# A change to a kernel

A Trainium2 kernel in raw Bass. Each change is traced through the code before it is run; then its result is given, and at the end why.

## The inputs

From the reference program:

~~~python
kernel_name = 'mk_cond_resid_d4_seqx_r4_9d0153'
~~~

The reference program's inputs, by name, type and shape:

~~~text
x: float32 [32, 64, 1024]
itok_B_78_3631: int32 [32]
itok_B_0_15: int32 [32]
itok_B_1_14: int32 [32]
itok_B_2_6: int32 [32]
L0_cond_log_dt: float32 [64]
L0_cond_C: float32 [64, 64, 2]
L0_cond_log_A_real: float32 [64, 64]
L0_cond_A_imag: float32 [64, 64]
L0_cond_D: float32 [64]
L1_cond_weight: float32 [16, 1024, 1024]
L2_cond_weight: float32 [16, 1024, 1024]
L3_cond_W_gate: float32 [2752, 1024]
L3_cond_W_up: float32 [2752, 1024]
L3_cond_W_down: float32 [1024, 2752]
L3_cond_A_gate: float32 [1, 16, 16, 1024]
L3_cond_B_gate: float32 [1, 16, 2752, 16]
L3_cond_A_up: float32 [1, 16, 16, 1024]
L3_cond_B_up: float32 [1, 16, 2752, 16]
L3_cond_A_down: float32 [1, 16, 16, 2752]
L3_cond_B_down: float32 [1, 16, 1024, 16]
~~~

## The kernel

This version passes the check below. Parts that the changes do not touch are left out, as marked.

~~~python
import math
from contextlib import ExitStack
import concourse.bass as bass
from concourse import mybir
F32 = mybir.dt.float32
F32R = mybir.dt.float32r
I32 = mybir.dt.int32
ALU = mybir.AluOpType
ACT = mybir.ActivationFunctionType
P = 128
B, H, L = 32, 64, 1024
LT = L // P
ROWS = B * H
NS = 64
KB = 32
KPAD = P + L
CH = 8
NCHUNK = H // CH
AHEAD = 2
TG = 2
RING = 4
PAIRS = CH // TG
assert PAIRS == RING == 4
WC = 4
WK = LT // 2
WN = L // 2
NPICK = 16
STEPS = (B + NPICK) // 2
SPARE = 3
assert STEPS <= B
FF = 2752
FT = -(-FF // P)
HALF = FF % P
TILE = 512
NTILE = ROWS // TILE
TB = TILE // H
R = 16
NST = 2
SEQ = B // NST
GR = 4
GS = SEQ // GR
GC = GS * H
KH = LT // 2
OPS_AT = 32768
ROWS_AT = OPS_AT + (18 * TILE + TILE) * 4
SPLIT = 8
GATHERED = SEQ * 3 * 16
TURN = 4
# ... lines 49 to 54 stand in the diff
B11, T2, B21, T1, T3, T4, B22 = range(7)
K0, K1 = S3, S4
HI = [6, 0, 8, 1, 12, 10, 4]
LO = [7, 3, 9, 2, 13, 11, 5]
CHUNK_HI = [6, 8, 0, 2]
CHUNK_LO = [7, 9, 1, 3]
P1, P6, P2, L11, P5, P7, P4, L21, L22, P3, L12 = range(1, 12)
USED = (P1, P6, P2, P5, P7, P4, P3)
V_U2, V_G0, V_SILU0, V_U4, V_U3, V_UP1, V_UP0, V_ACT0, V_RANK1, V_G1, V_SILU1, V_ACT1 = range(1, 13)
BANK_A, BANK_B, BANK_C, BANK_D, BANK_E, BANK_F, BANK_AD = range(7)
RANK_BANK = (1, 2)
PLACE_BANK, PLACE_REST = (6, 1), (4, 0)
SPANS = ((0, 3 * H), (5 * H, 8 * H), (2 * H, 6 * H))
TERMS_AT = (0, 4 * H, 7 * H)
TERMS = 11 * H
WHOLE_SPANS = ((0, 4 * H), (4 * H, 8 * H), (2 * H, 6 * H))
RANK_ROWS = (((0, 0, 48), (48, 0, 48), (96, 0, 32)),
             ((0, 80, 48), (48, 80, 48), (96, 96, 32)),
             ((0, 48, 32), (32, 48, 32), (64, 32, 64)))
RANK_LOADS = 16 * sum(len(pieces) for pieces in RANK_ROWS)
CHOSEN = (((0, 0, 48), (48, 64, 48), (96, 0, 32)),
          ((0, 16, 48), (48, 80, 48), (96, 32, 32)),
          ((0, 48, 16), (16, 0, 16), (32, 112, 16), (48, 64, 16), (64, 32, 32), (96, 0, 32)))
assert GC == 4 * H and 2 * GC == TILE and TERMS_AT[2] + GC == TERMS
GROUPS = 5
DOWN = ("d1", "d5", "l11", "d2", "d6", "l21", "d4", "d7", "l12", "d3", "l22")
SIDES = {p: GROUPS if p[0] == "d" else 2 for p in DOWN}
ROWS_OF = {p: GROUPS if p[0] == "d" else 1 for p in DOWN}
SIDE_AT = {p: sum(SIDES[q] for q in DOWN[:i]) for i, p in enumerate(DOWN)}
ROW_AT = {p: sum(ROWS_OF[q] for q in DOWN[:i]) for i, p in enumerate(DOWN)}
NSIDE, NROW = sum(SIDES.values()), sum(ROWS_OF.values())
PANELS = [(p, g) for p in DOWN for g in range(SIDES[p])]
ROW_END = [SIDE_AT[p] + (g if p[0] == "d" else 1) for p in DOWN for g in range(ROWS_OF[p])]
SIDE_FROM = {"d1": (0, 0), "d5": (1, 0), "d6": (0, 0), "d2": (0, 1), "d7": (1, 1), "d4": (1, 1), "d3": (0, 1)}
ROW_FROM = {"d1": (0, 0), "d5": (0, 0), "d6": (1, 1), "d2": (0, 1), "d7": (0, 0), "d4": (0, 1), "d3": (1, 1)}
QUARTER = {"l11": (0, 0), "l12": (0, 1), "l21": (1, 0), "l22": (1, 1)}
SUMMED_SIDE = ("d5", "d6", "d7", "d3")
SUMMED_ROW = ("d5", "d6", "d4", "d7")
RAWS = 3
BANKS = {"d1": 0, "d5": 4, "d2": 0, "l11": 0, "d6": 4, "d4": 0, "l21": 0, "d7": 4, "d3": 0, "l12": 0, "l22": 4}
NSUM, NTAKE = 4 * GROUPS, 14
AFTER_SHORT = tuple(SIDE_AT[p] for p in ("d2", "d4", "d3"))
def at_step(st, u, e):
    return u * 11 + (st * 11 * FT + e)
def emptied(st, u, v):
    return u * 12 + (st * 12 * FT + v)
def strips_done(st, u):
    return u * STRIPS + st * FT * STRIPS
def sides(st, n):
    return st * NSIDE + n
def row_panels(st, k):
    return st * NROW + k
def landed_in(st, n, per):
    return st * ((per + RAWS - 1 - n % RAWS) // RAWS) + n // RAWS + 1
def cut_count(st, u, i):
    return u * 7 + (st * 7 * FT + i + 1)
def ranks_in(st, u):
    return u * RANK_LOADS + (st * FT * RANK_LOADS + RANK_LOADS)
def acts_out(st, u):
    return u * 32 + (st * (FT + 1) * 32 + 32)
PI = float.fromhex("0x1.921fb4p+1")
TWO_PI = 2 * math.pi
TWO_PI_1 = 6.28125
TWO_PI_2 = TWO_PI - TWO_PI_1
LN2_1 = 0.693359375
LN2_2 = math.log(2) - LN2_1
MAGIC = 1.5 * 2 ** 23
def build(nc, ins, out):
    with ExitStack() as ctx:
        sem = lambda name: ctx.enter_context(nc.semaphore(name))
        def sb(stack, name, shape, dt=F32):
            return stack.enter_context(nc.sbuf_tensor(name, shape, dt))
        kpad = nc.dram_tensor("kpad", [H, KPAD], F32).ap()
        xs = nc.dram_tensor("kept_rows", [P, B, LT, H], F32).ap()
        acts = nc.dram_tensor("kept_acts", [NST, 2, FT, P, TILE], F32).ap()
        lora_a = nc.dram_tensor("picked_a", [NST, GR, P, 2, GS, LT * R], F32).ap()
        lora_ad = nc.dram_tensor("picked_ad", [NST, P, SEQ, FT, R], F32).ap()
        lora_b = nc.dram_tensor("picked_b", [NST, FT, P, 2, 2 * P], F32).ap()
        lora_bd = nc.dram_tensor("picked_bd", [NST, 2, 2, HALF, LT, P], F32).ap()
        Xs = ExitStack()
        X = sb(Xs, "X", [P, B + SPARE, LT, H])
        region = nc.sbuf_base
        REGION = 100 * 1024
        with ExitStack() as s:
            toep = sb(s, "toep", [P, RING, TG, L])
            u = sb(s, "u", [P, RING, TG, LT, B])
            urev = sb(s, "urev", [P, RING, TG, LT, B])
# ... lines 142 to 216 left out
        with placed(OPS_AT) as s:
# ... lines 218 to 222 left out
            rows = [sb(s, f"rows{k}", [P, KH, TILE], F32R) for k in range(14)]
# ... lines 224 to 279 left out
        ps = ctx.enter_context(nc.psum_tensor("ps", [P, 8, 512], F32))
# ... lines 281 to 293 left out
        u_in = [sem(f"u_in{i}") for i in range(RING)]
        toep_in = [sem(f"toep_in{i}") for i in range(RING)]
# ... lines 296 to 386 left out
        def bank(i):
            return ps[:, i, :]
        @block.sync
        def _(sp):
# ... lines 391 to 399 left out
            def load_toeplitz(g, i):
                base = kpad[bass.ds(g * TG, TG), 1:1 + L]
                src = bass.AP(tensor=base.tensor, offset=base.offset, ap=[[1, P], [KPAD, TG], [1, L]])
                sp.dma_start(toep[:, i], src).then_inc(toep_in[i], 16)
            def load_first_toeplitz():
                for e in range(TG):
                    base = kpad[e:e + 1, 1:1 + L]
                    src = bass.AP(tensor=base.tensor, offset=base.offset, ap=[[1, P], [KPAD, 1], [1, L]])
                    sp.dma_start(toep[:, 0, e:e + 1], src).then_inc(first_toep if e == 0 else toep_in[0], 16)
            def reload(c, k):
                q = c * PAIRS + k
                sp.wait_ge(conv_done, q - (RING - 1))
                if k == PAIRS:
                    sp.wait_ge(k_out, c * 16 + 32)
                load_toeplitz(q, k % RING)
                sp.wait_ge(x1_done, q - (RING - 1))
                load_inputs(q, k % RING)
            for q in range(RING):
# ... lines 418 to 426 left out
            for q in range(1, RING):
                load_toeplitz(q, q)
            with sp.Fori(0, NCHUNK - 1) as c:
                for k in range(PAIRS):
                    reload(c, RING + k)
            for k in range(RING, PAIRS):
# ... lines 433 to 463 left out
            def first_loads():
# ... lines 465 to 478 left out
                for k in range(2):
                    part = slice(k * SEQ, (k + 1) * SEQ)
# ... lines 481 to 503 left out
            def store_acts(st, u):
                rows = HALF if isinstance(u, int) and u == 0 else P
                for j, (act_, ready) in enumerate(((s0, V_ACT0), (s1, V_ACT1))):
                    sp.wait_ge(evict, emptied(st, u, ready))
                    sp.dma_start(acts[st, j, bass.ds(u, 1), 0:rows].rearrange("a p w -> (a p) w"),
                                 act_[0:rows]).then_inc(act_out, 16)
# ... lines 510 to 524 left out
            def load_side(st, n):
# ... lines 526 to 540 left out
                mine = slice(half * TILE, (half + 1) * TILE)
# ... lines 542 to 629 left out
            end = (NST - 1) * NTAKE
            sp.wait_ge(half_taken, 1)
            sp.dma_start(out[NTILE - 1, :, :, 0:2], resid[1][:, :, 0:2]).then_inc(last_out, 16)
            for ready, o in ((10, 2), (12, 4), (14, 6)):
                mine = slice(o, o + 2)
                sp.wait_ge(taken, end + ready)
# ... lines 636 to 638 left out
        def _(pool):
# ... lines 640 to 657 left out
            def gather_inner(st, s, units=slice(0, FT)):
# ... lines 659 to 663 left out
                ranks = slice(units.start * R, units.stop * R)
                pool.dma_start(lora_ad[st, :, s, units].rearrange("p u r -> p (u r)"),
                               ins["lora_ad"][one, :, ranks].rearrange("a p w -> (a p) w")).then_inc(landed(st, units), 16)
            def gather_outer(st, s, units=slice(0, FT)):
                one = picked(st, s)
                g, rows = s // GS, slice(s % GS * R, (s % GS + 1) * R)
                mine = slice(s % TB * R, (s % TB + 1) * R)
                pool.dma_start(lora_b[st, units, mine, s // TB],
                               ins["lora_b"][one, units].rearrange("a u r w -> (a u) r w")).then_inc(landed(st, units), 16)
                if units.stop == FT:
                    pool.dma_start(lora_bd[st, g // 2, g % 2, rows].rearrange("r o w -> r (o w)"),
# ... lines 675 to 679 left out
            def store(st, ready, j, half):
                pool.wait_ge(taken, st * NTAKE + ready)
                mine = slice(4 * half, 4 * half + 4)
                pool.dma_start(out[2 * st + j, :, :, mine], resid[j][:, :, mine]).then_inc(y_out, 16)
            def load_residual(tile):
                pool.wait_ge(x_saved[tile // 2], 16)
                for part in range(4):
                    mine = slice(2 * part, 2 * part + 2)
# ... lines 688 to 695 left out
            def down_loads(st):
                for ended, tile, part in ((4, 0, None), (7, 1, None), (9, None, 0), (11, None, 1), (13, None, 2), (16, None, 3)):
                    if part is not None and st:
                        continue
# ... lines 700 to 704 left out
            for s in range(SEQ // 2):
                gather_inner(0, s, slice(0, SPLIT))
# ... lines 707 to 724 left out
            for s in range(SEQ // 2, SEQ):
                gather_inner(0, s, slice(0, SPLIT))
            for s in range(SEQ):
                pool.wait_ge(conv_done, 2 * s + 1)
                gather_outer(0, s, slice(0, SPLIT))
# ... lines 730 to 750 left out
            for s in range(SEQ):
                gather_inner(0, s, slice(SPLIT, FT))
                gather_outer(0, s, slice(SPLIT, FT))
# ... lines 754 to 769 left out
        def _(act):
# ... lines 771 to 780 left out
            def kernel_out(c):
# ... lines 782 to 784 left out
                nc.scalar.activation(ksb[:], ps[0:KB, KBANK, 0:CH * KB].rearrange("a (c b) -> a c b", c=CH),
# ... lines 786 to 805 left out
            def step_rows_hi(seqs, g, half):
                act.wait_ge(chunk_done, g * WC + (2 * half + 2))
                mine = slice(half * WK, (half + 1) * WK)
# ... lines 809 to 860 left out
            def operand_hi(i, src):
                copy(rows[HI[i]][:], src).then_inc(bop_hi, 1)
            def rows_hi_of(i, j, half):
                copy(by_rows(rows[HI[i]][:]), rows_in(0, j, half)).then_inc(bop_hi, 1)
            def blocks_hi_of(i, j, half):
                for k in range(KH):
                    b0 = j * TB
                    copy(rows[HI[i]][:, k].rearrange("p (b h) -> p b h", h=H),
# ... lines 869 to 874 left out
            def projection_hi(st, g, half):
# ... lines 876 to 883 left out
                mine = slice(half * KH, (half + 1) * KH)
# ... lines 885 to 901 left out
            def ranks_placed(st, j):
                act.wait_ge(placed_done, st * 2 + j + 1)
                ends = 3 * H
                copy(tm[:, j, :, 0:2 * TERMS_AT[1]].rearrange("p c (k w) -> p c k w", k=2)[:, :, :, 0:ends],
                     ps[:, PLACE_BANK[j]:PLACE_BANK[j] + 2, 0:2 * ends].rearrange("p c (k w) -> p c k w", k=2))
# ... lines 907 to 918 left out
            def hi(st, u, i):
# ... lines 920 to 923 left out
                else:
                    k = (S1, S2, S3, S4).index(i)
                    first = isinstance(u, int) and u == 1
                    act.wait_ge(sums, u * 4 + (st * 4 * (FT - 1) - 4 + ((1, 2, 3, 4) if first else (1, 3, 2, 4))[k]))
# ... lines 928 to 1035 left out
            def first_carry(st):
# ... lines 1037 to 1039 left out
                copy(carry, ps[:, 0:4]).then_inc(carried, 1)
# ... lines 1041 to 1134 left out
        def _(dve):
# ... lines 1136 to 1155 left out
            V.memset(tick[:, 0:1], 0.0).then_inc(conv_free, RING)
# ... lines 1157 to 1213 left out
            def add_conv(c, i):
# ... lines 1215 to 1217 left out
                V.tensor_tensor(out=mi, in0=bank(i % RING).rearrange("p (e w) -> p e w", e=2),
                                in1=lmask[:].rearrange("p l b -> p (l b)").unsqueeze(1)
                                .to_broadcast([P, 2, LT * B]), op=ALU.mult).then_inc(conv_free, 1)
                dve.wait_ge(conv_free, q + (RING + 1))
                V.tensor_tensor(out=X[:, 0:B].rearrange("p b l h -> p h l b")[:, bass.ds(c * CH + 2 * i, 2)],
                                in0=masked[:, i % 2], in1=u[:, i % RING],
# ... lines 1224 to 1237 left out
            half, whole = ex[:, 10:12], ex[:, 4:6]
# ... lines 1239 to 1247 left out
            turn_op(V.tensor_scalar(whole, half, 1 / TWO_PI, None, ALU.mult))
# ... lines 1249 to 1255 left out
            turn_op(V.tensor_scalar(whole, whole, MAGIC, -MAGIC, ALU.add, ALU.add))
# ... lines 1257 to 1259 left out
            turn_op(V.scalar_tensor_tensor(out=ex[:, 8:10], in0=whole, scalar=-TWO_PI_1, in1=half,
# ... lines 1261 to 1264 left out
            turn_op(V.scalar_tensor_tensor(out=ex[:, 8:10], in0=whole, scalar=-TWO_PI_2, in1=ex[:, 8:10],
# ... lines 1266 to 1431 left out
            def add_last_conv():
                i = PAIRS - 1
                chan = (NCHUNK - 1) * CH + 2 * i
                for n, (e, first, end) in enumerate(((0, 0, LT), (1, 0, WK), (1, WK, LT))):
                    if first:
# ... lines 1437 to 1439 left out
                    done = ps[:, LAST_BANKS[n], 0:LT * B].rearrange("p (l b) -> p l b", l=LT)[:, first:end]
                    V.tensor_tensor(out=masked[:, i % 2, e, first:end], in0=done, in1=lmask[:, first:end],
                                    op=ALU.mult).then_inc(part_masked, 1)
                    dve.wait_ge(part_masked, n + 1)
                    V.tensor_tensor(out=X[:, 0:B].rearrange("p b l h -> p h l b")[:, chan + e, first:end],
                                    in0=masked[:, i % 2, e, first:end], in1=u[:, i % RING, e, first:end],
                                    op=ALU.add).then_inc(x1_done if first else early_rows, 1)
# ... lines 1447 to 1450 left out
            def step_rows_lo(both, g, half):
                lts = slice(half * WK, (half + 1) * WK)
                for k, seq in enumerate(both):
                    dve.wait_ge(rows_hi, g * 4 + (2 * half + k + 1))
                    mine = slice(k * H, (k + 1) * H)
# ... lines 1456 to 1458 left out
            def turned_rows(seq, k, at, n):
                rows = X[:, bass.ds(seq, 1), at * WK:(at + n) * WK].rearrange("p a l h -> p (a l) h")
                return V.tensor_tensor(out=rows, in0=ps[:, TURN + at:TURN + at + n].rearrange(
                    "p c (l w) -> p (c l) w", w=2 * H)[:, :, k * H:(k + 1) * H], in1=rows, op=ALU.add)
# ... lines 1463 to 1519 left out
            def rows_lo_of(i, j, half, count):
                dve.wait_ge(bop_hi, count)
                sub(by_rows(rows[LO[i]][:]), rows_in(j, half), by_rows(rows[HI[i]][:]).bitcast(F32)).then_inc(bop_lo, 1)
            def block_lo_of(i, j, half, k, count):
                dve.wait_ge(bop_hi, count)
                b0 = j * TB
                one = lambda place: rows[place][:, k].rearrange("p (b h) -> p b h", h=H)
                sub(one(LO[i]), X[:, b0:b0 + TB, half * KH + k], one(HI[i]).bitcast(F32)).then_inc(bop_lo, 1)
            def operand_lo(i, src, count):
                dve.wait_ge(bop_hi, count)
                sub(rows[LO[i]][:], src, rows[HI[i]][:].bitcast(F32)).then_inc(bop_lo, 1)
# ... lines 1531 to 1534 left out
            def projection_lo(st, g, half):
# ... lines 1536 to 1538 left out
                mine = slice(half * KH, (half + 1) * KH)
# ... lines 1540 to 1556 left out
            def ranks_lo(st, u):
                dve.wait_ge(lt_hi, u + (st * FT + 1))
                ends, rest = slice(96, P), slice(HALF, P)
                sub(lt[ends, 0:2], lraw[ends, 0:2], lt[ends, 0:2].bitcast(F32))
# ... lines 1561 to 1633 left out
            def half_unit(st):
                top, low = slice(0, HALF), slice(HALF, P)
# ... lines 1636 to 1749 left out
            def take(st, p, half, j, blocks=range(4)):
                o0, n = blocks[0], len(blocks)
                base = BANKS[p] + o0
                rows = resid[j][:, :, 4 * half + o0:4 * half + o0 + n]
                add(rows, ps[:, base:base + n].rearrange("p o (b h) -> p b o h", h=H), rows).then_inc(taken, 1)
            def add_carry(st, p, ready):
                dve.wait_ge(carried, 3 * st + ready)
                add(carry, ps[:, BANKS[p]:BANKS[p] + 4], carry).then_inc(carried, 1)
            def take_carry(st, ready, half, j):
                dve.wait_ge(carried, 3 * st + ready)
                rows = resid[j][:, :, 4 * half:4 * half + 4]
                add(rows, carry.rearrange("p o (b h) -> p b o h", h=H), rows).then_inc(taken, 1)
# ... lines 1762 to 1800 left out
            def take_first_half(st):
# ... lines 1802 to 1804 left out
                rows = resid[1][:, :, 0:2]
                add(rows, ps[:, base:base + 2].rearrange("p o (b h) -> p b o h", h=H), rows).then_inc(half_taken, 1)
# ... lines 1807 to 1867 left out
            def down_ranks(st):
                blocks = mask[HALF:P, 0:GC]
                dve.wait_ge(ad_done, strips_done(st, FT))
                for j in range(2):
                    for g in range(2):
                        cols = slice(g * GC, (g + 1) * GC)
                        ins_ = mul(tmp[HALF:P, j, cols], ps[g * HALF:(g + 1) * HALF, BANK_AD + j, cols], blocks)
                    ins_.then_inc(td_part, 1)
            dve.wait_ge(w_lo, base * WC + WC)
            group_lo_of(0)
            group_lo_of(1)
            add_last_half(last, 0, base - 1)
            block_lo_of(B11, 0, 0, 0, 1)
            add_last_half(last, 1, base - 1)
            dve.wait_ge(step_added, base + 2)
            V.memset(tick[:, 6:7], 0.0).then_inc(rows_done, 1)
            for k in range(1, KH):
                block_lo_of(B11, 0, 0, k, k + 1)
            for k in range(KH):
                block_lo_of(B21, 0, 1, k, KH + k + 1)
            half_unit_lo(0)
            group_lo_of(2)
            sub(by_rows(rraw[HI[T2]][:]), rows_in(1, 0), rows_in(0, 0)).then_inc(t_raw, 1)
            rows_lo_of(B22, 1, 1, 9)
            group_lo_of(3)
            operand_lo(T1, rraw[HI[T2]][:], 10)
            dve.wait_ge(mask_set, 4)
            for st in range(NST):
                if st:
                    dve.wait_ge(cleared, 2 * st + 2)
                ranks_part(st, 0)
                if st == 0:
                    dve.wait_ge(t_raw, 1)
                    sub(by_rows(rraw[LO[T2]][:]), rows_in(1, 1), by_rows(rraw[HI[T2]][:])).then_inc(t_raw, 1)
                    sub(by_rows(rraw[LO[T3]][:]), rows_in(1, 1), rows_in(1, 0)).then_inc(t3_raw, 1)
                    dve.wait_ge(t_raw, 2)
                    sub(by_rows(rraw[LO[T4]][:]), rows_in(0, 1), by_rows(rraw[LO[T2]][:])).then_inc(t4_raw, 1)
                    dve.wait_ge(t4_raw, 1)
                ranks_part(st, 1)
                ranks_cut(st, 0)
                ranks_cut(st, 1)
                ranks_lo(st, 0)
                if st == 0:
                    dve.wait_ge(x_saved[1], 16)
                lo(st, 1, A11)
                half_unit(st)
                with dve.Fori(2, FT - 1) as one:
                    unit(st, one)
                last_unit(st)
                for n in range(2, NSIDE):
                    whole = n < NSIDE - 1 and n + 1 not in AFTER_SHORT
                    if whole:
                        add_side(st, n + 1)
                    if st == NST - 1 and n == NSIDE - 1:
                        take_first_half(st)
                    panel_lo(st, n)
                    if whole:
                        add_row(st, n + 1)
                    if n + 2 in AFTER_SHORT:
                        add_side(st, n + 2)
                        add_row(st, n + 2)
                    if n == 3:
                        down_ranks(st)
                    take_product(st, n)
                    if st == 0:
                        new_rows_lo(n)
                if st == 0:
                    last_rows_lo()
                else:
                    take_last(st)
        @block.tensor
        def _(pe):
            mm = nc.tensor.matmul
            def kernels(c):
                pe.wait_ge(ge_ready, c + 1)
                if not isinstance(c, int) or c > 0:
                    pe.wait_ge(k_copied, c)
                for h in range(CH):
                    last = mm(ps[0:KB, KBANK, h * KB:(h + 1) * KB], lhsT=ge[:, h, KB:2 * KB],
                              rhs=ge[:, h, 0:KB], start=True, stop=True)
                last.then_inc(kmm_done, 1)
            def convolve(c, i, first=False):
                pe.wait_ge(u_in[i % RING], (c * (PAIRS // RING) + (i // RING + 1)) * 32)
                if first:
                    pe.wait_ge(first_toep, 16)
                else:
                    pe.wait_ge(toep_in[i % RING], (c * (PAIRS // RING) + (i // RING + 1)) * 16)
                pe.wait_ge(conv_free, c * PAIRS + (i + 1))
                for e in range(TG):
# ... lines 1957 to 1967 stand in the diff
            kernels(1)
            for i in range(1, PAIRS):
                convolve(0, i)
            kernels(AHEAD)
            with pe.Fori(1, NCHUNK - AHEAD) as c:
                for i in range(PAIRS):
                    convolve(c, i)
                kernels(c + AHEAD)
            def convolve_last(c, i):
                pe.wait_ge(u_in[i % RING], (c * (PAIRS // RING) + (i // RING + 1)) * 32)
                pe.wait_ge(toep_in[i % RING], (c * (PAIRS // RING) + (i // RING + 1)) * 16)
                pe.wait_ge(conv_free, c * PAIRS + (i + 1))
                for n, (e, first, end) in enumerate(((0, 0, LT), (1, 0, WK), (1, WK, LT))):
                    rows = urev[:, i % RING, e].rearrange("p l b -> p (l b)")
                    to = ps[:, LAST_BANKS[n], 0:LT * B]
                    for d in range(end):
                        l = max(first, d)
                        last = mm(to[:, l * B:end * B], lhsT=toep[:, i % RING, e, d * P:(d + 1) * P],
                                  rhs=rows[:, (l - d) * B:(end - d) * B], start=d == 0, stop=d == end - 1)
                    last.then_inc(conv_done if first else last_parts, 1)
            for c in range(NCHUNK - AHEAD, NCHUNK):
                for i in range(PAIRS):
                    if c == NCHUNK - 1 and i == PAIRS - 1:
                        convolve_last(c, i)
                    else:
                        convolve(c, i)
            def chunk(g, c, blocks=range(WK)):
                half, o = c // 2, c % 2
                if blocks[0] == 0:
                    pe.wait_ge(w_lo, g * WC + (c + 1 + WC))
                for k in blocks:
                    at = half * WK + k
                    first, end = at == 0, at == LT - 1
                    mm(bank(o), lhsT=rh[:, at], rhs=wh[c][:, k], start=first, stop=False)
                    mm(bank(o), lhsT=rh[:, at], rhs=wl[c][:, k], start=False, stop=False)
                    last = mm(bank(o), lhsT=rl[:, at], rhs=wh[c][:, k], start=False, stop=end)
                if blocks[-1] == WK - 1:
                    last.then_inc(chunk_done, 1)
            def turn_half(o):
                for k in range(WK):
                    last = nc.tensor.transpose(ps[:, TURN + o, k * P:(k + 1) * P],
                                               prod[:, (o * WK + k) * P:(o * WK + k + 1) * P], ident[:])
                return last
            def turn_product(g):
                pe.wait_ge(prod_copied, g * 2 + 5)
                pe.wait_ge(step_added, g + 2)
                turn_half(0)
                turn_half(1).then_inc(turned, 1)
            def first_chunks():
                for o in range(2):
                    pe.wait_ge(w_hi, o + 1)
                    pe.wait_ge(rows_hi, 2)
                    for k in range(WK):
                        mm(bank(o), lhsT=rh[:, k], rhs=wh[o][:, k], start=k == 0, stop=False)
                for o in range(2):
                    pe.wait_ge(w_lo, WC + o + 1)
                    for k in range(WK):
                        mm(bank(o), lhsT=rh[:, k], rhs=wl[o][:, k], start=False, stop=False)
                    pe.wait_ge(rows_cut, 4)
                    for k in range(WK):
                        last = mm(bank(o), lhsT=rl[:, k], rhs=wh[o][:, k], start=False, stop=False)
                    last.then_inc(chunk_done, 1)
                pe.wait_ge(rows_cut, 6)
                chunk(0, 2)
                chunk(0, 3)
            def high_rows_chunk(g):
                pe.wait_ge(w_lo, g * WC + (1 + WC))
                pe.wait_ge(rows_hi, g * 4 + 2)
                for k in range(WK):
                    mm(bank(0), lhsT=rh[:, k], rhs=wh[0][:, k], start=k == 0, stop=False)
                    mm(bank(0), lhsT=rh[:, k], rhs=wl[0][:, k], start=False, stop=False)
                pe.wait_ge(rows_cut, g * 4 + 4)
                for k in range(WK):
                    last = mm(bank(0), lhsT=rl[:, k], rhs=wh[0][:, k], start=False, stop=False)
                last.then_inc(chunk_done, 1)
            def picked_step(g, first=False, last=False):
                pe.wait_ge(prod_copied, g * 2 + 2)
                if first:
                    high_rows_chunk(g)
                else:
                    pe.wait_ge(rows_cut, g * 4 + 4)
                    chunk(g, 0)
                if not first:
# ... lines 2051 to 2066 left out
            for layer in range(2):
# ... lines 2068 to 2072 left out
                if layer:
                    picked_step(base, first=True)
# ... lines 2075 to 2078 left out
            def three(to, wh, wl, mh, ml, start, stop):
                mm(to, lhsT=wh, rhs=mh, start=start, stop=False)
                mm(to, lhsT=wh, rhs=ml, start=False, stop=False)
                return mm(to, lhsT=wl, rhs=mh, start=False, stop=stop)
            def row_blocks(to, hi, lo, i, start=False, stop=False, some=range(KH)):
                for k in some:
                    cols = slice(k * P, (k + 1) * P)
                    last = three(to, hi[:, cols], lo[:, cols], rows[HI[i]][:, k], rows[LO[i]][:, k],
# ... lines 2087 to 2090 left out
            def rank_block(g, hi, lo, half, i, k, start=False, stop=False):
                cols = slice(g % 2 * GC, (g % 2 + 1) * GC)
                at = half * KH + k
                return three(ps[:, RANK_BANK[g // 2], cols], hi[:, at], lo[:, at], rows[HI[i]][:, k, cols],
                             rows[LO[i]][:, k, cols], start and g % 2 == 0, stop and g % 2 == 1)
# ... lines 2096 to 2108 left out
            def first_rows():
                def both(first, half, i, k, start=False, stop=False):
                    for g in (first, first + 1):
# ... lines 2112 to 2141 left out
            def place_ranks(st, j):
# ... lines 2143 to 2146 left out
                ends, rest = 3 * H, 6 * H
                for c in range(2):
                    src = thl[j][:, c]
                    mm(ps[:, PLACE_BANK[j] + c, 0:ends], lhsT=sel[0], rhs=src[:, SPANS[0][0]:SPANS[0][1]], start=True, stop=True)
                    mm(ps[:, PLACE_BANK[j] + c, ends:rest], lhsT=sel[1], rhs=src[:, SPANS[1][0]:SPANS[1][1]], start=True, stop=True)
                    last = mm(ps[:, PLACE_REST[j], c * GC:(c + 1) * GC], lhsT=sel[2], rhs=src[:, SPANS[2][0]:SPANS[2][1]],
                              start=True, stop=True)
                last.then_inc(placed_done, 1)
            def add_ranks(to, c, j, stop, start=False):
                for k, (a, b) in enumerate(WHOLE_SPANS if start else SPANS):
                    at = TERMS_AT[k] - SPANS[k][0]
                    last = mm(ps[:, to, a:b], lhsT=lt[:, k, j, c], rhs=tm[:, j, c, at + a:at + b],
# ... lines 2159 to 2184 left out
            def project_down(st, u):
                pe.wait_ge(ad_hi, u + (st * FT + 1))
                pe.wait_ge(act_hi, u * 2 + (st * 2 * FT + 2))
                first = isinstance(u, int) and u == 0
                end = isinstance(u, int) and u == FT - 1
                for j in range(2):
                    for t in range(STRIPS):
                        s0 = j * TB + 2 * t
                        cols = slice(0, TILE) if first else slice(t * P, (t + 1) * P)
                        last = mm(ps[t * SW:(t + 1) * SW, BANK_AD + j, cols],
                                  lhsT=adt[:, s0:s0 + 2].rearrange("p s r -> p (s r)"),
                                  rhs=act_in[:, j, cols], start=first, stop=end)
                        if j == 1:
                            last.then_inc(ad_done, 1)
            def unit(st, u):
                first = isinstance(u, int)
                pe.wait_ge(op_lo, cut_count(st, u, A11))
                if not first:
# ... lines 2203 to 2205 left out
                if first and st == 0:
                    pe.wait_ge(bop_lo, 11)
                if not first:
# ... lines 2209 to 2216 left out
                pe.wait_ge(evict, emptied(st, u - 1, V_ACT1 if first else V_UP1))
# ... lines 2218 to 2220 left out
                if first and st == 0:
                    pe.wait_ge(bop_lo, 12)
                if not first:
# ... lines 2224 to 2226 left out
                if first:
                    pe.wait_ge(bop_lo, 13 if st == 0 else 20)
                if not first:
# ... lines 2230 to 2238 left out
            def side_by_rows(p, n, k, pair, o, start=False, stop=False):
                block = slice(pair * TILE + o * P, pair * TILE + (o + 1) * P)
                mine = slice(pair * TILE, (pair + 1) * TILE)
# ... lines 2242 to 2257 left out
            def quarter(st, p, stop):
                n, k = SIDE_AT[p], ROW_AT[p]
                cut_panel(st, n, k)
                for g in range(2):
                    cols = slice(g * GC, (g + 1) * GC)
                    for o in range(4):
                        block = slice(g * TILE + o * P, g * TILE + (o + 1) * P)
                        last = three(ps[:, BANKS[p] + o, cols], wdh[:, n % 2, block], wdl[:, n % 2, block],
                                     th[k % 2][:, cols], tl[k % 2][:, cols], g == 0, False)
                last.then_inc(panel_done, 1)
                pe.wait_ge(side_lo, sides(st, n + 2))
                for o in range(4):
                    block = slice(o * P, (o + 1) * P)
# ... lines 2271 to 2308 left out
def kernel(**inputs):
# ... lines 2310 to 2322 left out
    last = np.concatenate([wgu[-1, 0, :, :, :HALF], wgu[-1, 1, :, :, :HALF]], axis=-1)
    quarters = wgu[:-1].reshape(FT - 1, 2, P, 2, KH * P).transpose(0, 1, 3, 2, 4)
    wd = np.pad(f["L3_W_down"], ((0, 0), (0, pad))).reshape(LT, P, FT, P).transpose(2, 3, 0, 1)
    first = lambda a, axis: np.roll(a, 1, axis=axis)
# ... lines 2327 to 2331 left out
    arrays = {
# ... lines 2333 to 2345 left out
        "lora_ad": first(lad, 2).reshape(16, P, FT * R),
        "lora_b": first(lora_b, 1).reshape(16, FT, R, 2 * P),
# ... lines 2348 to 2358 left out
~~~

## The check

Each version is built for the chip and then run in the instruction-level simulator with its race detector on. The run must end, and the outputs must be finite and agree with the reference within bounds. A version can fail by a data race, a semaphore race, a deadlock, NaN or inf, wrong values, a read of memory that it has not written, or a refusal by the build. The simulator fills memory that was never written with NaN and refuses most reads of bytes that still belong to an earlier tile. The race detector takes semaphore waits and drains, with what follows from them, as order. Queue order serves between TensorE's matmuls and transposes, except in the row-tile case below; on another engine it does not order a compute instruction's write after an earlier compute instruction's read, whatever the distance. It also counts as data races, when nothing orders them, two engines on one PSUM bank and 32-partition quadrant, reads included; two matmuls from different row tiles of one tiling mode into one bank and quadrant; and two Pool instructions in which different Q7 cores both read or both write the same 16 partitions, the cores being counted from each operand's start partition. A wait on an engine's compute instruction covers its earlier compute instructions. Most reads of SBUF or PSUM bytes last written under another tensor's name are refused, padding included.

## Change 1, to the kernel above

~~~diff
--- before.py
+++ after.py
@@ -49,6 +49,7 @@
 LAST_BANKS = (3, 4, 5)
 STRIPS = 4
 SW = P // STRIPS
+PARTS = (((0, 1, 2, 3, 4), (5, 6, 7)), ((1, 2, 3, 4), (0, 5, 6, 7)))
 CHUNK_LINKS = 11
 assert HALF == P // 2 and ROWS_AT == (B + SPARE) * LT * H * 4
 A11, S2, A12, S1, S3, A22, S4 = range(7)
@@ -1957,11 +1958,20 @@
                     if first and e == 1:
                         pe.wait_ge(toep_in[0], 16)
                     rows = urev[:, i % RING, e].rearrange("p l b -> p (l b)")
-                    for d in range(LT):
+                    whole, strips = PARTS[e]
+                    order = whole + strips if e == 0 else strips + whole
+                    for d in order:
                         n = (LT - d) * B
-                        last = mm(ps[:, i % RING, (e + 1) * LT * B - n:(e + 1) * LT * B],
-                                  lhsT=toep[:, i % RING, e, d * P:(d + 1) * P], rhs=rows[:, 0:n],
-                                  start=d == 0, stop=d == LT - 1)
+                        cols = slice((e + 1) * LT * B - n, (e + 1) * LT * B)
+                        begins, ends = d == order[0], d == order[-1]
+                        if d in whole:
+                            last = mm(ps[:, i % RING, cols], lhsT=toep[:, i % RING, e, d * P:(d + 1) * P],
+                                      rhs=rows[:, 0:n], start=begins, stop=ends)
+                            continue
+                        for t in range(STRIPS):
+                            mm(ps[t * SW:(t + 1) * SW, i % RING, cols],
+                               lhsT=toep[:, i % RING, e, d * P + t * SW:d * P + (t + 1) * SW],
+                               rhs=rows[:, 0:n], start=begins, stop=ends)
                 last.then_inc(conv_done, 1)
             kernels(0)
             convolve(0, 0, first=True)
~~~

### Trace

1. The diff, hunk by hunk.
   - Hunk 1 adds the module constant `PARTS`, one pair of `d` tuples per `e`. It touches no memory.
   - Hunk 2 rewrites the matmul loop of `convolve` on `pe`. It keeps `toep`, `urev` and bank `i % RING`, changes the order of `d` and the start and stop flags, and splits some `d` into four 32-partition outputs. `last` is assigned only in the whole branch, and no wait is altered.

2. Coverage of `d`. For e=0, `whole` is (0,1,2,3,4) and `strips` is (5,6,7), so `order` is 0,1,2,3,4,5,6,7. For e=1, `whole` is (1,2,3,4) and `strips` is (0,5,6,7), so `order` is 0,5,6,7,1,2,3,4. Each list holds all eight values of `range(LT)` once, since LT = 1024/128 = 8. TG is 2, so `PARTS[e]` is indexed at 0 and 1 only. No product is lost or doubled.

3. Columns. `cols = slice((e + 1) * LT * B - n, (e + 1) * LT * B)` has LT*B = 256.
   - e=0, d=0: n=256, columns 0..255. d=4: n=128, columns 128..255. d=7: n=32, columns 224..255.
   - e=1, d=0: columns 256..511. d=5: n=96, columns 416..511. d=4: columns 384..511.
   These are the removed slice's values. Each output is at most 256 fp32 within one 2 KiB bank, and `rows[:, 0:n]` matches it in width.

4. Strip operands. For t=3 and d=7 the stationary slice is 7*128+96 = 992 to 1024, inside L=1024. Output row m of a matmul is column m of `lhsT`, so columns `d*P + 32t ..` belong on partitions `32t ..`, which is where `ps[t * SW:(t + 1) * SW]` starts. SW = 128/4 = 32, giving starts 0, 32, 64, 96. The Trainium skill's TensorE page takes the column tile from the output's start partition at exactly those values. The contraction stays at 128 partitions from 0, so the row tile is the full array in every case.

5. Does the build accept a 32-column fp32 matmul placed off column 0? `toep` and `urev` use the default F32. `kernels` already uses 32 stationary columns at output 0:32, and `project_down` issues 32-column stationaries into `ps[t * SW:(t + 1) * SW, ...]` through the same `mm`. The dtype of `adt` is on a left-out line, so that precedent is not exact for fp32. The alignment rule is met, and no printed rule ties it to a dtype; the Trainium skill does not say more about fp32 here. A small uncertainty remains.

6. Written bits for e=0. d=0 is whole with `begins` true: it clears the bits of bank i on all four quadrants, overwrites columns 0..255 and sets their bits. d=1..4 add over all partitions. The strips d=5,6,7 carry start False, and each adds on one quadrant at columns 160..255, 192..255 and 224..255, whose bits are set. The final strip round sets stop, which has no effect on the sum.

7. Written bits for e=1. Here d=0 is a strip, so four matmuls carry start True. Could t=1's start wipe t=0's fresh result? The skill's PSUM page says that a first matmul clears the whole bank but only on the quadrants it writes, so t=1 clears partitions 32..63 only. Each strip overwrites columns 256..511 of its own quadrant and sets the bits there.
   e=0's bits in columns 0..255 are cleared as well, but its data stays and no later matmul of this call writes there. After that d=5,6,7 add by strips and d=1..4 add whole, at columns 288.., 320.., 352.. and 384..511, all with bits set. Only summation order differs for fp32.

8. Group state at the switch. e=0 ends with stop on d=7 in all four strips, so each quadrant gets its stop before e=1's start on that quadrant. e=1 ends with stop on whole d=4, covering all quadrants. The stop covering fewer columns than the start was already true of the removed d=7 stop (32 columns), so no new kind of imbalance appears.

9. Order on TensorE. A whole matmul with d=4 is followed by strip d=5 in the same bank and quadrants, and e=1 goes back from strips to whole. The check exempts only different row tiles from queue order, and all of these share rows 0..127. Distinct column tiles write disjoint quadrants. No race arises.

10. Completion signal. `last.then_inc(conv_done, 1)` sits after the loop over `e`. The `mm` calls of the strips do not rebind `last`: would that leave the increment on an early instruction? At e=0 it ends at d=4, with strips 5..7 after it, which would be too early for that half alone. At e=1 the order finishes with whole 1,2,3,4, so `last` is the e=1, d=4 matmul, the very last issued. A wait on it covers all earlier strips. `add_conv` and `reload`, which rewrites `toep`, therefore still come after every read. The count is still one per call, so the `conv_done` thresholds hold.

11. Input waits. `u_in`, `toep_in` and `conv_free` come before the loop unchanged. In the first call, `first_toep` covers `toep[:, 0, 0:1]`; the new code reads only `toep[:, 0, 0]` at e=0, and the `toep_in[0]` wait stands before the e=1 strips. Each `d` reads within the loaded 1024 columns, so nothing unwritten is read.

12. Names. `whole`, `strips`, `order`, `cols`, `begins` and `ends` are locals of `convolve`; `STRIPS` and `SW` precede `PARTS`. `convolve_last` is untouched and keeps its own order. In the `Fori` over c, `d`, `e`, `t` are Python integers and only the waits use the register.

13. Weighing. No printed line yields a race, a wrong sum or a lost wait. The riskiest new access is the group of four start=True strips at e=1, d=0 into a bank holding e=0's result; the per-quadrant clear that leaves data alone closes it, and the whole d=4 at the end carries the signal. The remaining doubt is a builder rule on fp32 column tiles. The forecast is a pass.

Verdict before the run: it passes the check (chance of passing: 86 in 100).

### Result

The version passed the check.

## Why change 1 passed

A near version failed with a data race:

~~~text
RaceCondition: Single-core race (core 0)
READ(toep) without proper synchronization with prior op WRITE(toep) that updates toep_in0 to 16, but this READ only waited on toep_in0 >= 0. The prior op is SDMA packets on HWDGE queue of SP (qSPDynamicHW) engines 0,1,2,3,4,5,6,7,8,9,10,11,12,13,14,15 (#17 on engine 0).
Prior Instruction I-98 :  SP DMACopy out=[dt.float32@toep_set+1024:[[8192, 128], [1, 1024]]] in=[dt.float32@kpad_set+1153:[[1, 128], [1, 1024]]] queue=qSPDynamicHW mode=Copy oob_is_err=True cce_op=AluOpType.bypass single_packet=False ant_dge_precooked=True  update:S[toep_in0]+=16
[cut]
~~~

From that version to this one:

~~~diff
--- before.py
+++ after.py
@@ -1964,13 +1964,13 @@
                         n = (LT - d) * B
                         cols = slice((e + 1) * LT * B - n, (e + 1) * LT * B)
-                        first, end = d == order[0], d == order[-1]
+                        begins, ends = d == order[0], d == order[-1]
                         if d in whole:
                             last = mm(ps[:, i % RING, cols], lhsT=toep[:, i % RING, e, d * P:(d + 1) * P],
-                                      rhs=rows[:, 0:n], start=first, stop=end)
+                                      rhs=rows[:, 0:n], start=begins, stop=ends)
                             continue
                         for t in range(STRIPS):
                             mm(ps[t * SW:(t + 1) * SW, i % RING, cols],
                                lhsT=toep[:, i % RING, e, d * P + t * SW:d * P + (t + 1) * SW],
-                               rhs=rows[:, 0:n], start=first, stop=end)
+                               rhs=rows[:, 0:n], start=begins, stop=ends)
                 last.then_inc(conv_done, 1)
             kernels(0)
~~~

The place most easily broken is the parameter `first` of `convolve`. It selects `pe.wait_ge(first_toep, 16)` at the top and, inside the loop over `e`, guards `if first and e == 1:` before `pe.wait_ge(toep_in[0], 16)`. The new loop needs start and stop flags of its own, and it names them `begins, ends = d == order[0], d == order[-1]`, so `first` still holds True when `e` reaches 1.

The near version wrote `first, end = ...` there. In the call `convolve(0, 0, first=True)`, the last trip of e=0 has d=7, while `order[0]` is 0, so `first` became False. The `e == 1` guard then failed and the wait on `toep_in[0]` was skipped.

The message fits: the unsynchronised read is of `toep`, it "only waited on toep_in0 >= 0", and the prior write is the SP DMA of 1024 columns at offset 1024, the e=1 half of slot 0. The reading instruction is cut off; it is likely one of the e=1 matmuls.

The rule comes from the check: the race detector takes semaphore waits and drains, with what follows from them, as order, and with the wait on `toep_in[0]` skipped no printed line orders the e=1 reads after that DMA. The strips keep legal starts and per-quadrant clears, as the PSUM page states.

The trace in hindsight. The forecast was right. Step 11 decided it: it places the `toep_in[0]` wait before the e=1 strips. It does not say that the guard hangs on `first` surviving the e=0 loop; step 12 lists the new locals without noting that none rebinds `first`. Step 13 ranks the four start=True strips as the riskiest access, while the near version broke at the wait; the strips do hold.

Step 8's "so no new kind of imbalance appears" is false: in the removed loop start and stop were both whole, while e=1 now starts by four strips and stops by one whole matmul.

The pass settles, for the builder and simulator, step 5's doubt on fp32 column tiles, which rested on an unseen dtype. On a chip: not run.

To carry over. When a rewritten inner loop adds flag variables to a function, check that none rebinds a parameter which a later trip of the outer loop tests to decide on a semaphore wait.
